# A change to a kernel

A Trainium2 kernel in raw Bass. Each change is traced through the code before it is run; then its result is given, and at the end why.

## The inputs

From the reference program:

~~~python
kernel_name = 'mk_cond_seq_d4_seqx_r4_b946c6'
~~~

The reference program's inputs, by name, type and shape:

~~~text
x: float32 [4, 512, 256]
cond_1024: float32 [4, 256]
L0_cond_norm1_w: float32 [256]
L0_cond_film1_w: float32 [256, 512]
L0_cond_film1_b: float32 [512]
L0_cond_q_w: float32 [256, 256]
L0_cond_q_b: float32 [256]
L0_cond_k_w: float32 [256, 256]
L0_cond_k_b: float32 [256]
L0_cond_v_w: float32 [256, 256]
L0_cond_v_b: float32 [256]
L0_cond_proj_w: float32 [256, 256]
L0_cond_proj_b: float32 [256]
L0_cond_norm2_w: float32 [256]
L0_cond_film2_w: float32 [256, 512]
L0_cond_film2_b: float32 [512]
L0_cond_mlp_w1: float32 [256, 1024]
L0_cond_mlp_b1: float32 [1024]
L0_cond_mlp_w2: float32 [1024, 256]
L0_cond_mlp_b2: float32 [256]
L1_cond_mat_qkv_w: float32 [768, 256]
L1_cond_q_bias: float32 [256]
L1_cond_v_bias: float32 [256]
L1_cond_scale_mul: float32 [1, 16, 1, 1]
L1_cond_proj_w: float32 [256, 256]
L1_cond_proj_b: float32 [256]
L1_cond_ada_w: float32 [1536, 256]
L1_cond_ada_b: float32 [1536]
L1_cond_fc1_w: float32 [1024, 256]
L1_cond_fc1_b: float32 [1024]
L1_cond_fc2_w: float32 [256, 1024]
L1_cond_fc2_b: float32 [256]
L2_cond_Wqkv: float32 [256, 768]
L2_cond_bqkv: float32 [768]
L2_cond_Wproj: float32 [256, 256]
L2_cond_bproj: float32 [256]
L2_cond_W1: float32 [256, 1024]
L2_cond_b1: float32 [1024]
L2_cond_W2: float32 [1024, 256]
L2_cond_b2: float32 [256]
L2_cond_Wt: float32 [256, 1536]
L2_cond_bt: float32 [1536]
L2_cond_g1: float32 [256]
L2_cond_be1: float32 [256]
L2_cond_g2: float32 [256]
L2_cond_be2: float32 [256]
L3_cond_ln_g: float32 [256]
L3_cond_ln_b: float32 [256]
L3_cond_Wg: float32 [256, 256]
L3_cond_bg: float32 [256]
L3_cond_Wb: float32 [256, 256]
L3_cond_bb: float32 [256]
L3_cond_Wqkv: float32 [768, 256]
L3_cond_bqkv: float32 [768]
L3_cond_Wp: float32 [256, 256]
L3_cond_bp: float32 [256]
L3_cond_W1: float32 [1024, 256]
L3_cond_b1: float32 [1024]
L3_cond_W2: float32 [256, 1024]
L3_cond_b2: float32 [256]
~~~

## The kernel

This version passes the check below. Parts that the changes do not touch are left out, as marked.

~~~python
from contextlib import ExitStack
import concourse.bass as bass
from concourse import mybir
F32 = mybir.dt.float32
F32R = mybir.dt.float32r
ALU = mybir.AluOpType
ACT = mybir.ActivationFunctionType
AX_X = mybir.AxisListType.X
LAYERS, BATCH, TOK, DIM, HID = 4, 4, 512, 256, 1024
HEADS, HD = 16, 16
P = 128
CH = DIM // P
TT = TOK // P
MT = HID // P
UNITS = HEADS // 4
JOBS = LAYERS * BATCH
TICKS = UNITS * TT
LEAD = 6
RING = 4
SBANKS = 3
PROBS = 8
BLK = 64
KS = 3 * HD
EPS = (1e-6, 1e-6, 1e-5, 1e-5)
SCALE = (DIM ** -0.5, 1.0, HD ** -0.5, 1.0)
C_Q, C_K, C_V, C_B1, C_MB, C_G, C_BE, N_COL = 0, 2, 4, 6, 14, 22, 26, 30
R_PB, R_FB, R_LB, POST_ROWS = 0, DIM, 2 * DIM, 3 * DIM
GATE_ROWS = 2 * DIM
LAYER_ROWS = POST_ROWS + GATE_ROWS
R_QK, R_SM, HEAD_ROWS = 0, 2 * DIM, 2 * DIM + HEADS
def layer(j):
    return j // BATCH
def batch(j):
    return j % BATCH
def multi(j):
    return layer(j) > 0
def prep(j):
    at = {t: [] for t in range(TICKS)}
    if j >= JOBS:
        return at
    at[0] += [("hT1", j, c) for c in range(CH)]
    if layer(j) == 1:
        at[2] += [("qktok", j, 0), ("qktok", j, 1)]
        at[3] += [("qkss", j, 0), ("qktok", j, 2), ("qkss", j, 1)]
        at[4] += [("qktok", j, 3), ("qkss", j, 2)]
        at[5] += [("qkss", j, 3), ("qkroot", j, 0), ("v", j, 0)]
        at[6] += [("qkrs", j, 0), ("v", j, 1), ("qknorm", j, 0), ("qknorm", j, 1)]
        at[7] += [("qknorm", j, 2), ("qknorm", j, 3)] + [(x, j, i) for i in range(2) for x in "qk"]
        at[7] += [("stack", UNITS * j, 0)]
    else:
        at[2] += [("q", j, 0)]
        at[3] += [("k", j, 0)]
        at[4] += [("q", j, 1)]
        at[5] += [("k", j, 1)]
        at[6] += [("v", j, 0), ("stack", UNITS * j, 0)]
        at[7] += [("v", j, 1)]
    at[9] += [("stack", UNITS * j + 1, 0)]
    at[12] += [("stack", UNITS * j + 2, 0)]
    return at
def post(j):
    at = {t: [] for t in range(TICKS)}
    if multi(j):
        at[1] += [("oT1", j, c) for c in range(TT)]
        at[2] += [("oT2", j, c) for c in range(CH)]
        at[3] += [("proj", j, 0)]
        at[4] += [("proj", j, 1)]
        at[5] += [("stat2", j, 0)]
        at[6] += [("norm2", j, 0)]
    if layer(j) < LAYERS - 1:
        at[7] += [("hT2", j, c) for c in range(CH)]
        for m, t in enumerate((8, 8, 9, 9, 10, 10, 11, 11)):
            at[t] += [("fc1", j, m)]
        at[10] += [("gelu", j, 0)]
        at[12] += [("gelu", j, 1)]
        for t in range(TT):
            at[12 + t] += [("fc2", j, t)]
    else:
        for t in range(TT):
            at[7 + t] += [("final", j, t)]
    return at
def spread(main, rest):
    out, n = [], 0
    for i, step in enumerate(main):
        out.append(step)
        upto = len(rest) * (i + 1) // len(main)
        out += rest[n:upto]
        n = upto
    return out + rest[n:]
def single_window(w):
    j, n = w - 1, w + 1
    hT2, fc1, fc2 = [], [], []
    if j >= 0:
        hT2 = [("hT2", j, c) for c in range(CH)]
        fc1 = [("fc1", j, m) for m in range(MT)]
        fc2 = [("fc2", j, t) for t in range(TT)]
    steps = hT2[:1] + [("scores0", w, 0)] + hT2[1:] + [("scores0", w, 1)] + fc1[:1]
    steps += [("soft0", w, 0), ("scores0", w, 2)] + fc1[1:2] + [("soft0", w, 1), ("scores0", w, 3)] + fc1[2:3]
    steps += [("soft0", w, 2)] + [("hT1", n, c) for c in range(CH)] + fc1[3:4] + [("soft0", w, 3)]
    if j >= 0:
# ... lines 100 to 106 left out
    stats = [("stat2", w, 0)]
    norms = [("norm2", w, 0)]
    if n + 1 <= BATCH + 1:
        stats += [("stat1", n + 1, 0)]
# ... lines 111 to 116 left out
    load = [("load_qkv", 1, i) for i in range(3)]
# ... lines 118 to 130 left out
    before, after = post(w - 1), prep(w + 1)
    plan, last = [], layer(w) == LAYERS - 1
# ... lines 133 to 186 left out
def mod_rows(l):
    return 2 if l < LAYERS - 1 else 1
# ... lines 189 to 210 left out
PLAN = plan_steps()
RINGED = ("hT1", "v", "qktok", "q", "k", "max", "shift", "oT1", "oT2", "proj", "hT2", "fc1",
          "fc2", "gate", "modrow", "mod", "pT0", "av0")
NTH, USE, USES = {}, {}, []
# ... lines 215 to 227 left out
PIECES = [s for s in PLAN if s[0].startswith("split")]
CUTS = [s for s in PLAN if s[0] in ("hT1", "hT2", "oT2", "av0")]
def nth(kind, a, i=0):
    return NTH[(kind, a, i)]
def use(kind, a, i=0):
    return USE[(kind, a, i)] + 1
def cond_blocks_kernel(nc, x, cond, cols, rows, wqkv, wp, w1, w2, wmod, wgate, out):
    x_v = x.rearrange("b (t p) d -> p b t d", p=P)
    out_v = out.rearrange("b (t p) d -> p b t d", p=P)
    with ExitStack() as ctx:
        def sb(name, shape, dt=F32):
            return ctx.enter_context(nc.sbuf_tensor(name, shape, dt))
        def sem(name):
            return ctx.enter_context(nc.semaphore(name))
        X = sb("X", [P, BATCH * TT, DIM])
        ident = sb("ident", [P, P])
        colv = sb("colv", [P, LAYERS, N_COL])
# ... lines 245 to 265 left out
        gates = sb("gates", [P, 2, 2 * DIM])
        tok1 = sb("tok1", [P, TT, DIM])
        tok2 = sb("tok2", [P, TT, DIM])
# ... lines 269 to 273 left out
        qk = sb("qk", [P, 4, TOK])
        sq = sb("sq", [P, TOK])
        mrow = sq[0:BATCH, :]
        qh = sb("qh", [P, 2, TOK], F32R)
        ql = sb("ql", [P, 2, TOK], F32R)
        kh = sb("kh", [P, 2, TOK], F32R)
        kl = sb("kl", [P, 2, TOK], F32R)
        SQ = [sb(f"SQ{i}", [P, 2, TOK], F32R) for i in range(4)]
        SK = [sb(f"SK{i}", [P, 2, TOK], F32R) for i in range(4)]
        VW = HEADS * (HD + 1)
        V = [sb(f"V{i}", [P, TT, VW + 16]) for i in range(2)]
# ... lines 285 to 295 left out
        ss = sb("ss", [P, TT, 2 * HEADS])
        rs = sb("rs", [P, TT, 2 * HEADS])
        rcp = sb("rcp", [P, 2, HEADS])
        nm0 = sb("nm0", [P, TT])
        nb0 = sb("nb0", [P, TT])
        sum0 = sb("sum0", [P, TT])
        rc0 = sb("rc0", [P, TT])
        ST = [ctx.enter_context(nc.psum_tensor(f"ST{i}", [P, TOK], F32)) for i in range(SBANKS)]
        AVB = ctx.enter_context(nc.psum_tensor("AVB", [P, TOK], F32))
        ring = [ctx.enter_context(nc.psum_tensor(f"ring{i}", [P, TOK], F32)) for i in range(RING)]
        def bank(kind, a, i=0):
            return ring[USE[(kind, a, i)] % RING]
        kinds = sorted({s[0] for s in PLAN if not s[0].startswith("load") and s[0] != "stack"})
        done = {k: sem("done_" + k) for k in kinds}
        pe_ring = sem("pe_ring")
        pe_scores = sem("pe_scores")
        pe_av = sem("pe_av")
        pe_s0 = sem("pe_s0")
        unit_out = sem("unit_out")
        hi_ready = sem("hi_ready")
        sq_ready = sem("sq_ready")
        var1, var2 = sem("var1"), sem("var2")
        hi_in = {k: sem("hi_" + k) for k in ("hT1", "hT2", "oT2", "av0")}
        w_hi = sem("w_hi")
        rstd1, rstd2 = sem("rstd1"), sem("rstd2")
# ... lines 321 to 323 left out
        y1, y2 = sem("y1"), sem("y2")
        stacked = [sem(f"stacked{i}") for i in range(4)]
        shifted = [sem(f"shifted{i}") for i in range(2)]
        x_in = [sem(f"x_in{b}") for b in range(BATCH)]
        cond_in, cols_in, rows_in = sem("cond_in"), sem("cols_in"), sem("rows_in")
        raw_in, in_w2 = sem("raw_in"), sem("in_w2")
        in_mod = [sem(f"in_mod{i}") for i in range(2)]
        in_gate, in_rowp, in_rowg = sem("in_gate"), sem("in_rowp"), sem("in_rowg")
        out_sem = sem("out_sem")
        dve_seq, act_seq, pool_seq = sem("dve_seq"), sem("act_seq"), sem("pool_seq")
        const_ready = sem("const_ready")
        cond_ready = sem("cond_ready")
        e_ready = sem("e_ready")
        clip_ready = sem("clip_ready")
        first_in = [sem(f"first_in{n}") for n in range(sum(s[1] == 0 for s in PIECES))]
        def STACK_IN(u):
            return 16 * 12 * ((u - UNITS * BATCH) // 4 + 1)
        def SHIFT_IN(u):
            return 16 * 2 * ((u - UNITS * BATCH) // 2 + 1)
        def slot_free(eng, u):
            if u - 4 >= UNITS * BATCH:
                eng.wait_ge(pe_scores, nth("scores", u - 4, 4 * TT - 1))
        def unit_job(u):
            return u // UNITS
        def wcond(l):
            return condS if l in (1, 2) else condT
        parts_of = {"split_qkv": (wqkv_h, wqkv_l), "split_wp": (wp_h, wp_l), "split_w1": (w1_h, w1_l)}
        def piece(kind, a, i):
            if a == 0:
                return gT[:, PIECES.index((kind, a, i)), :].rearrange("p (c n) -> p c n", c=CH)
            return raw[:, :, :]
        def whole(act, kind, a, i):
            n = CUTS.index((kind, a, i))
            if n >= 2:
                act.wait_ge(done[CUTS[n - 2][0]], nth(*CUTS[n - 2]))
            return full[:, n % 2, :]
        block = ctx.enter_context(nc.Block())
        @block.sync
        def _(sp):
            sp.dma_start(condT[:, :, :], cond.rearrange("(c p) b -> p c b", p=P)).then_inc(cond_in, 16)
            sp.dma_start(colv[:, :, :], cols).then_inc(cols_in, 16)
            sp.dma_start(X[:, 0:TT, :], x_v[:, 0]).then_inc(x_in[0], 16)
            for kind, a, i in PLAN:
# ... lines 367 to 397 left out
                elif kind == "load_gate":
# ... lines 399 to 405 left out
                    sp.dma_start(rowg[:, :], rows[r:r + GATE_ROWS].partition_broadcast(P)).then_inc(in_rowg, 16)
                elif kind == "stack":
                    j, g = divmod(a, UNITS)
                    sp.wait_ge(done["k"], nth("k", j, 1))
                    sp.wait_ge(done["q"], nth("q", j, 1))
                    slot_free(sp, a)
                    sp.wait_ge(const_ready, 1)
                    for stack, parts in ((SQ[a % 4], (qh, ql, qh)), (SK[a % 4], (kh, kh, kl))):
                        for r, part in enumerate(parts):
                            for par in range(2):
                                src = part[2 * HD * g + HD * par:2 * HD * g + HD * par + HD, :, :]
                                dst = stack[BLK * par + HD * r:BLK * par + HD * r + HD, :, :]
                                sp.dma_start(dst.bitcast(F32), src.bitcast(F32)).then_inc(stacked[a % 4], 16)
                elif kind == "shift":
                    sp.wait_ge(done["shift"], nth("shift", a))
                    for par in range(2):
                        d = SQ[a % 4][BLK * par + KS:BLK * par + KS + 1, :, :]
                        dst = bass.AP(d.tensor, d.offset, [[2 * TOK, 1], [P, 8], [1, P]]).bitcast(F32)
                        r = 32 * (a % 2) + 8 * par
                        s = cT[r:r + 8, :]
                        src = bass.AP(s.tensor, s.offset, [[P, 8], [P, 1], [1, P]]).bitcast(F32)
                        sp.dma_start(dst, s.bitcast(F32)).then_inc(shifted[a % 2], 16)
                elif kind == "final":
                    sp.wait_ge(done["final"], nth("final", a, i))
                    sp.dma_start(out_v[:, batch(a), i], tok2[:, i, :]).then_inc(out_sem, 16)
            sp.wait_ge(out_sem, 16 * BATCH * TT)
        @block.tensor
        def _(pe):
            def claim(kind, a, i):
                n = USE[(kind, a, i)]
                if n >= RING:
                    k, b, m = USES[n - RING]
                    pe.wait_ge({"proj": y1, "fc2": y2}.get(k, hi_in.get(k, done[k])), nth(k, b, m))
                return ring[n % RING]
            def product(out, stationary, moving, first, last):
                (sh, sl), (mh, ml) = stationary, moving
                pe.matmul(out, sh, mh, start=first, stop=False)
                pe.matmul(out, sh, ml, start=False, stop=False)
                return pe.matmul(out, sl, mh, start=False, stop=last)
            pe.wait_ge(const_ready, 1)
            for kind, a, i in PLAN:
                o = claim(kind, a, i) if kind in RINGED else None
                mm = None
                if kind in ("q", "k", "qktok", "v"):
                    pe.wait_ge(done["hT1"], nth("hT1", a, CH - 1))
                    pe.wait_ge(done["split_qkv"], nth("split_qkv", layer(a), 2))
                if kind == "modrow":
# ... lines 453 to 455 left out
                    for c in range(CH):
                        mm = pe.matmul(o[0:BATCH, :], wcond(a)[:, c, :], src[:, c, :],
                                       start=(c == 0), stop=(c == CH - 1))
                elif kind == "mod":
# ... lines 460 to 485 left out
                elif kind in ("q", "k"):
                    off = DIM * (kind == "k") + i * P
                    if layer(a) == 1:
                        pe.wait_ge(done["qknorm"], nth("qknorm", a, TT - 1))
                        for t in range(TT):
                            mm = pe.transpose(o[:, t * P:(t + 1) * P], qk[:, t, off:off + P], ident[:, :])
# ... lines 492 to 495 left out
                elif kind == "max":
                    if i == 0:
                        pe.wait_ge(stacked[a % 4], STACK_IN(a))
                    n, c = i % 4, i // 4
                    r = BLK * (n % 2)
# ... lines 501 to 505 left out
                elif kind == "scores":
# ... lines 507 to 509 left out
                    if t >= SBANKS:
                        pe.wait_ge(done["scores"], t + 1 - SBANKS)
                    else:
                        pe.wait_ge(exp0, BATCH * TT)
                    r = BLK * (n % 2)
                    mm = pe.matmul(ST[t % SBANKS][:, :], SK[a % 4][r:r + KS + 1, n // 2, c * P:(c + 1) * P],
                                   SQ[a % 4][r:r + KS + 1, n // 2, :], start=True, stop=True)
                    mm.then_inc(pe_scores, 1)
                    continue
                elif kind == "av":
                    j, g = divmod(a, UNITS)
# ... lines 521 to 525 left out
                    for n in range(4):
                        pe.wait_ge(done["scores"], 4 * t + n + 1)
                        h = 4 * g + n
                        mm = pe.matmul(AVB[32 * n:32 * n + 32, :], V[j % 2][:, i, (HD + 1) * h:(HD + 1) * h + 32],
                                       probs[:, (4 * t + n) % PROBS, :],
                                       start=(i == 0), stop=(i == TT - 1))
                    mm.then_inc(pe_av, 1)
                    continue
                elif kind == "scores0":
                    t = nth("scores0", a, i) - 1
                    if i == 0:
                        pe.wait_ge(done["q"], nth("q", a, 1))
                        pe.wait_ge(done["k"], nth("k", a, 1))
                    if t >= SBANKS:
                        pe.wait_ge(exp0, t + 1 - SBANKS)
                    for c in range(CH):
                        mm = pe.matmul(ST[t % SBANKS][:, :], qk[:, c, i * P:(i + 1) * P], qk[:, 2 + c, :],
                                       start=(c == 0), stop=(c == CH - 1))
                    mm.then_inc(pe_s0, 1)
                    continue
                elif kind == "pT0":
                    pe.wait_ge(done["soft0"], nth("soft0", a, i))
                    for t in range(TT):
                        mm = pe.transpose(o[:, t * P:(t + 1) * P], probs[:, i, t * P:(t + 1) * P], ident[:, :])
                elif kind == "av0":
                    pe.wait_ge(done["pT0"], nth("pT0", a, TT - 1))
                    pe.wait_ge(done["v"], nth("v", a, 1))
                    for t in range(TT):
                        mm = pe.matmul(o[:, :], V[a % 2][:, t, i * P:(i + 1) * P], oU[:, t, :],
                                       start=(t == 0), stop=(t == TT - 1))
                elif kind == "oT1":
                    pe.wait_ge(unit_out, UNITS * (a + 1 - BATCH))
                    for g in range(UNITS):
                        mm = pe.transpose(o[:, g * P:(g + 1) * P], oU[:, g, i * P:(i + 1) * P], ident[:, :])
                elif kind == "oT2":
                    pe.wait_ge(done["oT1"], nth("oT1", a, TT - 1))
                    for t in range(TT):
                        mm = pe.transpose(o[:, t * P:(t + 1) * P], tok2[:, t, i * P:(i + 1) * P], ident[:, :])
                elif kind == "proj":
                    if multi(a):
                        pe.wait_ge(done["oT2"], nth("oT2", a, CH - 1))
                    else:
# ... lines 568 to 588 left out
                if mm is not None:
                    mm.then_inc(pe_ring, 1)
        @block.scalar
        def _(act):
# ... lines 593 to 595 left out
            for kind, a, i in PLAN:
                if kind.startswith("split"):
# ... lines 598 to 601 left out
                    if a > 0:
                        last = {"split_qkv": ("v", a * BATCH - 1, 1), "split_wp": ("proj", a * BATCH - 1, 1),
                                "split_w1": ("fc1", a * BATCH - 1, MT - 1)}[kind]
                        act.wait_ge(pe_ring, use(*last))
                    act.activation(hi[:, :, DIM * i:DIM * (i + 1)], piece(kind, a, i), ACT.Copy).then_inc(w_hi, 1)
                elif kind == "headscale":
                    act.wait_ge(clip_ready, 1)
# ... lines 609 to 631 left out
                elif kind == "v":
                    act.wait_ge(pe_ring, use(kind, a, i))
                    if i == 0 and a >= 2:
                        if multi(a - 2):
                            act.wait_ge(pe_av, nth("av", UNITS * (a - 1) - 1, TT - 1))
                        else:
                            act.wait_ge(pe_ring, use("av0", a - 2, 1))
                    src = bank(kind, a, i)
                    if multi(a):
                        if layer(a) == 1 and batch(a) < 2 and i == 0:
                            act.wait_ge(done["vones"], batch(a) + 1)
                        for t in range(2):
                            dst = V[a % 2][:, 2 * i + t, 0:VW].rearrange("p (h e) -> p h e", e=HD + 1)[:, :, 0:HD]
                            ins = act.activation(dst, src[:, t * DIM:(t + 1) * DIM].rearrange("p (h d) -> p h d", d=HD),
                                                 ACT.Copy)
                        ins.then_inc(done["v"], 1)
                    else:
                        act.activation(V[a % 2][:, 2 * i:2 * i + 2, 0:DIM],
                                       src[:, :].rearrange("p (t d) -> p t d", t=2), ACT.Copy).then_inc(done["v"], 1)
                elif kind == "qkss":
                    t = nth(kind, a, i) - 1
                    act.wait_ge(done["qktok"], t + 1)
                    if t >= 1:
                        act.wait_ge(done["qkss"], t)
                    act.activation(sq[:, :], qk[:, i, :], ACT.Square).then_inc(sq_ready, 1)
                elif kind == "qkroot":
                    act.wait_ge(ss_ready, nth(kind, a))
                    act.activation(rs[:, :, :], ss[:, :, :], ACT.Sqrt).then_inc(done[kind], 1)
                elif kind in ("q", "k"):
                    l = layer(a)
                    act.wait_ge(pe_ring, use(kind, a, i))
                    col = (C_Q if kind == "q" else C_K) + i
                    if l == 0:
                        if a > 0:
                            act.wait_ge(pe_s0, nth("scores0", a - 1, TT - 1))
                        act.activation(qk[:, 2 * (kind == "k") + i, :], bank(kind, a, i)[:, :], ACT.Identity,
                                       bias=colv[:, l, col:col + 1]).then_inc(done[kind], 1)
                    else:
                        if a > BATCH:
                            for g in range(UNITS):
                                act.wait_ge(stacked[g], STACK_IN(UNITS * (a - 1) + g))
                        hi = qh if kind == "q" else kh
                        if l == 1:
                            act.activation(hi[:, i, :], bank(kind, a, i)[:, :], ACT.Copy).then_inc(hi_ready, 1)
                        else:
                            act.activation(hi[:, i, :], bank(kind, a, i)[:, :], ACT.Identity,
                                           bias=colv[:, l, col:col + 1]).then_inc(hi_ready, 1)
                elif kind == "scores":
                    n = nth("scores", a, i) - 1
                    act.wait_ge(pe_scores, n + 1)
                    if n >= PROBS:
                        act.wait_ge(pe_av, (n - PROBS) // 4 + 1)
                    elif n == 0:
                        act.wait_ge(pe_ring, use("pT0", BATCH - 1, TT - 1))
                    act.activation(probs[:, n % PROBS, :], ST[n % SBANKS][:, :], ACT.Exp,
                                   scale=SCALE[layer(unit_job(a))]).then_inc(done["scores"], 1)
                elif kind == "scores0":
                    t = nth("scores0", a, i) - 1
                    act.wait_ge(nb_ready, t + 1)
                    if t >= TT:
                        act.wait_ge(pe_ring, use("pT0", a - 1, i))
                        act.wait_ge(done["soft0"], nth("soft0", a - 1, i))
                    act.activation(probs[:, i, :], ST[t % SBANKS][:, :], ACT.Exp, bias=nb0[:, i:i + 1],
                                   scale=SCALE[0], accum_out=sum0[:, i:i + 1]).then_inc(exp0, 1)
                elif kind == "pT0":
# ... lines 697 to 699 left out
                    act.activation(oU[:, :, i * P:(i + 1) * P],
                                   bank(kind, a, i)[:, :].rearrange("p (k q) -> p k q", k=TT),
                                   ACT.Copy).then_inc(done[kind], 1)
                elif kind == "av0":
                    act.wait_ge(pe_ring, use(kind, a, i))
# ... lines 705 to 710 left out
                elif kind == "av" and i == TT - 1:
# ... lines 712 to 715 left out
                    if g == 0 and j == BATCH:
                        act.wait_ge(pe_ring, use("av0", j - 1, 1))
                    act.activation(oU[:, g, :], AVB[:, :], ACT.Copy).then_inc(unit_out, 1)
                elif kind == "oT2":
                    l = layer(a)
# ... lines 721 to 735 left out
        def _(dve):
            n_seq = [0]
            def link(ins):
                n_seq[0] += 1
                ins.then_inc(dve_seq, 1)
                dve.wait_ge(dve_seq, n_seq[0])
# ... lines 742 to 746 left out
            link(nc.vector.reciprocal(condE[:, :, :], condR[:, :, :]))
            nc.vector.tensor_tensor(condS[:, :, :], condT[:, :, :], condE[:, :, :], ALU.mult).then_inc(cond_ready, 1)
            dve.wait_ge(cols_in, 16)
            for kind, a, i in PLAN:
# ... lines 751 to 756 left out
                elif kind == "mod":
# ... lines 758 to 772 left out
                    link(nc.vector.tensor_tensor(sc, sc, be, ALU.mult))
                    nc.vector.tensor_tensor(modb[:, q, n:n + 2, :], sc, sh, ALU.add).then_inc(done["mod"], 1)
                elif kind == "fc1":
                    dve.wait_ge(pe_ring, use(kind, a, i))
# ... lines 777 to 782 left out
                    nc.vector.tensor_scalar(gT[:, i, :], bank(kind, a, i)[:, :], colv[:, layer(a), col:col + 1],
                                            None, ALU.add).then_inc(done[kind], 1)
                elif kind in ("hT1", "hT2", "oT2", "av0"):
                    dve.wait_ge(hi_in[kind], nth(kind, a, i))
# ... lines 787 to 792 left out
                elif kind == "gate":
# ... lines 794 to 798 left out
                    elif a - 2 >= BATCH:
                        dve.wait_ge(done["final"], nth("final", a - 2, TT - 1))
                    nc.vector.tensor_tensor(gates[:, a % 2, :], bank(kind, a)[:, :],
                                            rowg[:, :], ALU.add
                                            ).then_inc(done["gate"], 1)
                elif kind in ("stat1", "stat2"):
# ... lines 805 to 817 left out
                    if l == 0:
                        link(ins)
                        link(nc.vector.tensor_tensor(var[:, w, :], mv[:, w, :, 0], mv[:, w, :, 0], ALU.mult))
                        ins = nc.vector.tensor_tensor(var[:, w, :], var[:, w, :], mv[:, w, :, 1], ALU.add)
                    ins.then_inc(done[kind], 1)
                elif kind in ("norm1", "norm2"):
                    w = int(kind == "norm2")
                    l, b = layer(a), batch(a)
                    dst = tok2 if w else tok1
                    dve.wait_ge(rstd2 if w else rstd1, nth(kind, a))
                    if w:
                        if multi(a):
                            dve.wait_ge(pe_ring, use("oT2", a, CH - 1))
                        if a > 0 and not multi(a):
                            dve.wait_ge(pe_ring, use("hT2", a - 1, CH - 1))
                    elif a > 0:
                        dve.wait_ge(pe_ring, use("hT1", a - 1, CH - 1))
                    for t in range(TT):
                        if l == 0:
                            ins = nc.vector.tensor_scalar(dst[:, t, :], X[:, TT * b + t, :], rstd[:, w, t:t + 1],
                                                          None, ALU.mult)
                        else:
                            ins = nc.vector.tensor_scalar(dst[:, t, :], X[:, TT * b + t, :], mv[:, w, t, 0:1],
                                                          rstd[:, w, t:t + 1], ALU.subtract, ALU.mult)
                    ins.then_inc(done[kind], 1)
                elif kind == "qktok":
                    dve.wait_ge(pe_ring, use(kind, a, i))
                    if a == BATCH:
                        dve.wait_ge(pe_s0, nth("scores0", BATCH - 1, TT - 1))
                    else:
                        dve.wait_ge(pe_ring, use("k", a - 1, 1))
                    nc.vector.tensor_tensor(qk[:, i, :], bank(kind, a, i)[:, :], rowh[:, R_QK:R_QK + TOK],
                                            ALU.add).then_inc(done[kind], 1)
                elif kind == "qkss":
                    t = nth(kind, a, i) - 1
                    dve.wait_ge(sq_ready, t + 1)
                    if a > BATCH and i == 0:
                        dve.wait_ge(done["qkroot"], nth("qkroot", a - 1))
                    nc.vector.tensor_reduce(ss[:, i, :], sq[:, :].rearrange("p (h d) -> p h d", d=HD),
                                            AX_X, ALU.add).then_inc(done[kind], 1)
                elif kind == "qkroot":
                    dve.wait_ge(done["qkss"], nth("qkss", a, TT - 1))
                    nc.vector.tensor_scalar(ss[:, :, :], ss[:, :, :], 1e-24, None, ALU.max).then_inc(ss_ready, 1)
                elif kind == "qkrs":
                    dve.wait_ge(done["qkroot"], nth("qkroot", a))
                    link(nc.vector.reciprocal(rs[:, :, :], rs[:, :, :]))
                    dve.wait_ge(done["headscale"], 1)
                    nc.vector.tensor_tensor(rs[:, :, 0:HEADS], rs[:, :, 0:HEADS],
                                            smrow[:, :].unsqueeze(1).to_broadcast([P, TT, HEADS]), ALU.mult
                                            ).then_inc(done[kind], 1)
                elif kind == "qknorm":
                    dve.wait_ge(done["qkrs"], nth("qkrs", a))
                    r = rs[:, i, :].unsqueeze(2).to_broadcast([P, 2 * HEADS, HD])
                    v = qk[:, i, :].rearrange("p (h d) -> p h d", d=HD)
                    nc.vector.tensor_tensor(v, v, r, ALU.mult).then_inc(done[kind], 1)
                elif kind in ("q", "k"):
                    if not multi(a):
                        continue
                    l = layer(a)
                    col = (C_Q if kind == "q" else C_K) + i
                    hi, lo = (qh, ql) if kind == "q" else (kh, kl)
                    dve.wait_ge(hi_ready, (nth(kind, a, i) - nth(kind, BATCH, 0)) * 2 + 1 + (kind == "k"))
                    if l == 1:
                        nc.vector.tensor_tensor(lo[:, i, :], bank(kind, a, i)[:, :], hi[:, i, :].bitcast(F32),
                                                ALU.subtract).then_inc(done[kind], 1)
                    else:
                        nc.vector.scalar_tensor_tensor(out=lo[:, i, :], in0=bank(kind, a, i)[:, :],
                                                       scalar=colv[:, l, col:col + 1], in1=hi[:, i, :].bitcast(F32),
                                                       op0=ALU.add, op1=ALU.subtract).then_inc(done[kind], 1)
                elif kind == "max":
                    n, c = i % 4, i // 4
                    col = ((n % 2) * 2 + n // 2) * TT + c
                    dve.wait_ge(pe_ring, use(kind, a, i))
                    if i == 0 and a - 2 >= UNITS * BATCH:
                        dve.wait_ge(pe_ring, use("shift", a - 2))
                    nc.vector.tensor_reduce(m16[:, a % 2, col:col + 1], bank(kind, a, i)[:, :], AX_X, ALU.max,
                                            negate=True).then_inc(done["max"], 1)
                elif kind == "shift":
                    dve.wait_ge(pe_ring, use(kind, a))
                    if a - 2 >= UNITS * BATCH:
                        dve.wait_ge(shifted[a % 2], SHIFT_IN(a - 2))
                    nc.vector.tensor_copy(cT[32 * (a % 2):32 * (a % 2) + 16, :], bank(kind, a)[0:16, 0:P]).then_inc(done["shift"], 1)
                elif kind == "scores0":
                    t = nth(kind, a, i) - 1
                    dve.wait_ge(pe_s0, t + 1)
                    if t >= TT:
                        dve.wait_ge(exp0, t + 1 - TT)
                    link(nc.vector.tensor_reduce(nm0[:, i:i + 1], ST[t % SBANKS][:, :], AX_X, ALU.max, negate=True))
                    nc.vector.tensor_scalar(nb0[:, i:i + 1], nm0[:, i:i + 1], SCALE[0], None, ALU.mult
                                            ).then_inc(nb_ready, 1)
                elif kind == "soft0":
                    dve.wait_ge(exp0, nth(kind, a, i))
                    link(nc.vector.reciprocal(rc0[:, i:i + 1], sum0[:, i:i + 1]))
                    nc.vector.tensor_scalar(probs[:, i, :], probs[:, i, :], rc0[:, i:i + 1], None,
                                            ALU.mult).then_inc(done["soft0"], 1)
                elif kind == "oT1":
                    dve.wait_ge(pe_ring, use(kind, a, i))
                    if i == 0 and layer(a - 1) < LAYERS - 1:
                        dve.wait_ge(pe_ring, use("hT2", a - 1, CH - 1))
                    elif i == 0:
                        dve.wait_ge(out_sem, 16 * nth("final", a - 1, TT - 1))
                    b = bank(kind, a, i)[:, :].rearrange("p (h e) -> p h e", e=32)
                    link(nc.vector.reciprocal(rcp[:, i % 2, :], b[:, :, HD]))
# ... lines 921 to 923 left out
                elif kind in ("proj", "fc2"):
# ... lines 925 to 935 left out
                    else:
                        nc.vector.tensor_tensor(tmp[:, i, :], bank(kind, a, i)[:, 0:DIM], rowp[:, off:off + DIM],
                                                ALU.add).then_inc(y2, 1)
        @block.gpsimd
        def _(pool):
            n_seq = [0]
            def link(ins):
                n_seq[0] += 1
                ins.then_inc(pool_seq, 1)
                pool.wait_ge(pool_seq, n_seq[0])
            link(nc.gpsimd.memset(ident[:, :], 0.0))
            pool.wait_ge(dve_seq, 1)
            nc.gpsimd.affine_select(out=ident[:, :], in_=ident[:, :], compare_op=ALU.not_equal, fill=1.0, base=0,
                                    pattern=[[-1, P]], channel_multiplier=1).then_inc(const_ready, 1)
            for kind, a, i in PLAN:
                if kind.startswith("split"):
                    hi, lo = [w[:, :, DIM * i:DIM * (i + 1)] for w in parts_of[kind]]
                    pool.wait_ge(w_hi, PIECES.index((kind, a, i)) + 1)
                    nc.gpsimd.tensor_tensor(lo, piece(kind, a, i), hi.bitcast(F32), ALU.subtract
                                            ).then_inc(done[kind], 1)
                elif kind in ("stat1", "stat2"):
                    w, l = int(kind == "stat2"), layer(a)
                    pool.wait_ge(done[kind], nth(kind, a))
                    src = var[:, w, :] if l == 0 else mv[:, w, :, 1]
                    if a > 0:
                        pool.wait_ge(done["norm2" if w else "norm1"], nth("norm2" if w else "norm1", a - 1))
                    link(nc.gpsimd.tensor_scalar(rstd[:, w, :], src, EPS[l], None, ALU.add))
                    nc.gpsimd.tensor_tensor(rstd[:, w, :], rstd[:, w, :], mhalf[:, 0:TT], ALU.pow
                                            ).then_inc(rstd2 if w else rstd1, 1)
                elif kind in ("proj", "fc2"):
                    l, b = layer(a), batch(a)
                    n, t = (2, 2 * i) if kind == "proj" else (1, i)
                    pool.wait_ge(y1 if kind == "proj" else y2, nth(kind, a, i))
                    y = tmp[:, t:t + n, :]
                    if l in (1, 2):
                        pool.wait_ge(done["gate"], nth("gate", a))
                        off = 0 if kind == "proj" else DIM
                        g = gates[:, a % 2, off:off + DIM].unsqueeze(1).to_broadcast([P, n, DIM])
                        link(nc.gpsimd.tensor_tensor(y, y, g, ALU.mult))
                    xs = X[:, TT * b + t:TT * b + t + n, :]
                    if kind == "proj":
                        pool.wait_ge(done["norm1"], nth("norm1", a))
                    else:
                        pool.wait_ge(done["norm2"], nth("norm2", a))
                    nc.gpsimd.tensor_tensor(xs, xs, y, ALU.add).then_inc(done[kind], 1)
                    if l == LAYERS - 1 and i == 0:
                        pool.wait_ge(done["gate"], nth("gate", a))
                        gm, bt = gates[:, a % 2, 0:DIM], gates[:, a % 2, DIM:2 * DIM]
                        link(nc.gpsimd.tensor_tensor(sq[:, 0:DIM], gm, rowp[:, R_LB:R_LB + DIM], ALU.mult))
                        nc.gpsimd.tensor_tensor(gm, gm, rowp[:, R_FB:R_FB + DIM], ALU.mult)
                        link(nc.gpsimd.tensor_tensor(bt, bt, sq[:, 0:DIM], ALU.add))
                elif kind == "final":
                    l, b = layer(a), batch(a)
                    pool.wait_ge(done["norm2"], nth("norm2", a))
                    t = tok2[:, i, :]
                    link(nc.gpsimd.tensor_tensor(t, t, gates[:, a % 2, 0:DIM], ALU.mult))
                    link(nc.gpsimd.tensor_tensor(t, t, gates[:, a % 2, DIM:2 * DIM], ALU.add))
                    nc.gpsimd.tensor_tensor(t, t, X[:, TT * b + i, :], ALU.add).then_inc(done["final"], 1)
LOG100 = 4.605170185988092
def kernel(**inputs):
    import numpy as np
    import concourse.bacc as bacc
    from concourse.bass_utils import run_bass_kernel_spmd
    g = {k: np.asarray(v) for k, v in inputs.items()}
    one, zero = np.ones(DIM, np.float32), np.zeros(DIM, np.float32)
    def regroup(w):
        return w.reshape(HEADS, HD, 3, -1).transpose(2, 0, 1, 3).reshape(3 * DIM, -1)
    def parts(w, order):
        return np.concatenate([w[..., DIM * n:DIM * (n + 1)] for n in order], axis=-1)
    def by_unit(w, blocks):
        out = [w[..., DIM * n:DIM * (n + 1)] for n in range(w.shape[-1] // DIM)]
        for n in range(blocks):
            v = out[n].reshape(-1, UNITS, 2, 2, HD).transpose(0, 2, 1, 3, 4)
            out[n] = v.reshape(w.shape[:-1] + (DIM,))
        return np.concatenate(out, axis=-1)
    wqkv = np.stack([
        np.concatenate([g["L0_cond_q_w"], g["L0_cond_k_w"], g["L0_cond_v_w"]], axis=1),
        by_unit(g["L1_cond_mat_qkv_w"].T, 2), by_unit(g["L2_cond_Wqkv"], 2), by_unit(regroup(g["L3_cond_Wqkv"]).T, 2)])
    wp = np.stack([g["L0_cond_proj_w"], g["L1_cond_proj_w"].T, g["L2_cond_Wproj"], g["L3_cond_Wp"].T])
    w1 = np.stack([g["L0_cond_mlp_w1"], g["L1_cond_fc1_w"].T, g["L2_cond_W1"]])
    w2 = np.stack([g["L0_cond_mlp_w2"], g["L1_cond_fc2_w"].T, g["L2_cond_W2"]])
    ada1, adab1 = g["L1_cond_ada_w"].T, g["L1_cond_ada_b"]
    ada2, adab2 = g["L2_cond_Wt"], g["L2_cond_bt"]
# ... lines 1019 to 1047 left out
    for name, a in host.items():
        a = np.ascontiguousarray(a)
        arrays[f"in_{name}"] = a
        args.append(nc.dram_tensor(f"in_{name}", a.shape, mybir.dt.from_np(a.dtype), kind="ExternalInput").ap())
    out = nc.dram_tensor("out", (BATCH, TOK, DIM), F32, kind="ExternalOutput").ap()
# ... lines 1053 to 1056 left out
~~~

## The check

Each version is built for the chip and then run in the instruction-level simulator with its race detector on. The run must end, and the outputs must be finite and agree with the reference within bounds. A version can fail by a data race, a semaphore race, a deadlock, NaN or inf, wrong values, a read of memory that it has not written, or a refusal by the build. The simulator fills memory that was never written with NaN and refuses most reads of bytes that still belong to an earlier tile. The race detector takes semaphore waits and drains, with what follows from them, as order. Queue order serves between TensorE's matmuls and transposes, except in the row-tile case below; on another engine it does not order a compute instruction's write after an earlier compute instruction's read, whatever the distance. It also counts as data races, when nothing orders them, two engines on one PSUM bank and 32-partition quadrant, reads included; two matmuls from different row tiles of one tiling mode into one bank and quadrant; and two Pool instructions in which different Q7 cores both read or both write the same 16 partitions, the cores being counted from each operand's start partition. A wait on an engine's compute instruction covers its earlier compute instructions. Most reads of SBUF or PSUM bytes last written under another tensor's name are refused, padding included.

## Change 1, to the kernel above

~~~diff
--- before.py
+++ after.py
@@ -45,8 +45,8 @@
         at[4] += [("qktok", j, 3), ("qkss", j, 2)]
         at[5] += [("qkss", j, 3), ("qkroot", j, 0), ("v", j, 0)]
         at[6] += [("qkrs", j, 0), ("v", j, 1), ("qknorm", j, 0), ("qknorm", j, 1)]
-        at[7] += [("qknorm", j, 2), ("qknorm", j, 3)] + [(x, j, i) for i in range(2) for x in "qk"]
-        at[7] += [("stack", UNITS * j, 0)]
+        at[7] += [("qknorm", j, 2), ("qknorm", j, 3), ("q", j, 0), ("k", j, 0)]
+        at[8] += [("q", j, 1), ("k", j, 1), ("stack", UNITS * j, 0)]
     else:
         at[2] += [("q", j, 0)]
         at[3] += [("k", j, 0)]
@@ -77,6 +77,7 @@
     else:
         for t in range(TT):
             at[7 + t] += [("final", j, t)]
+            at[10 + t] += [("store", j, t)]
     return at
 def spread(main, rest):
     out, n = [], 0
@@ -305,7 +306,7 @@
         ring = [ctx.enter_context(nc.psum_tensor(f"ring{i}", [P, TOK], F32)) for i in range(RING)]
         def bank(kind, a, i=0):
             return ring[USE[(kind, a, i)] % RING]
-        kinds = sorted({s[0] for s in PLAN if not s[0].startswith("load") and s[0] != "stack"})
+        kinds = sorted({s[0] for s in PLAN if not s[0].startswith("load") and s[0] not in ("stack", "store")})
         done = {k: sem("done_" + k) for k in kinds}
         pe_ring = sem("pe_ring")
         pe_scores = sem("pe_scores")
@@ -335,6 +336,8 @@
         cond_ready = sem("cond_ready")
         e_ready = sem("e_ready")
         clip_ready = sem("clip_ready")
+        gates_ready = sem("gates_ready")
+        final_dve = sem("final_dve")
         first_in = [sem(f"first_in{n}") for n in range(sum(s[1] == 0 for s in PIECES))]
         def STACK_IN(u):
             return 16 * 12 * ((u - UNITS * BATCH) // 4 + 1)
@@ -425,8 +428,9 @@
                         s = cT[r:r + 8, :]
                         src = bass.AP(s.tensor, s.offset, [[P, 8], [P, 1], [1, P]]).bitcast(F32)
                         sp.dma_start(dst, s.bitcast(F32)).then_inc(shifted[a % 2], 16)
-                elif kind == "final":
-                    sp.wait_ge(done["final"], nth("final", a, i))
+                elif kind == "store":
+                    last = a == JOBS - 1 and i % 2
+                    sp.wait_ge(final_dve if last else done["final"], i // 2 + 1 if last else nth("final", a, i))
                     sp.dma_start(out_v[:, batch(a), i], tok2[:, i, :]).then_inc(out_sem, 16)
             sp.wait_ge(out_sem, 16 * BATCH * TT)
         @block.tensor
@@ -539,8 +543,8 @@
                     if t >= SBANKS:
                         pe.wait_ge(exp0, t + 1 - SBANKS)
                     for c in range(CH):
-                        mm = pe.matmul(ST[t % SBANKS][:, :], qk[:, c, i * P:(i + 1) * P], qk[:, 2 + c, :],
-                                       start=(c == 0), stop=(c == CH - 1))
+                        mm = product(ST[t % SBANKS][:, :], [x[:, c, i * P:(i + 1) * P] for x in (qh, ql)],
+                                     [x[:, c, :] for x in (kh, kl)], c == 0, c == CH - 1)
                     mm.then_inc(pe_s0, 1)
                     continue
                 elif kind == "pT0":
@@ -661,21 +665,17 @@
                     l = layer(a)
                     act.wait_ge(pe_ring, use(kind, a, i))
                     col = (C_Q if kind == "q" else C_K) + i
-                    if l == 0:
-                        if a > 0:
-                            act.wait_ge(pe_s0, nth("scores0", a - 1, TT - 1))
-                        act.activation(qk[:, 2 * (kind == "k") + i, :], bank(kind, a, i)[:, :], ACT.Identity,
-                                       bias=colv[:, l, col:col + 1]).then_inc(done[kind], 1)
+                    if a > BATCH:
+                        for g in range(UNITS):
+                            act.wait_ge(stacked[g], STACK_IN(UNITS * (a - 1) + g))
+                    elif a > 0:
+                        act.wait_ge(pe_s0, nth("scores0", a - 1, TT - 1))
+                    hi = qh if kind == "q" else kh
+                    if l == 1:
+                        act.activation(hi[:, i, :], bank(kind, a, i)[:, :], ACT.Copy).then_inc(hi_ready, 1)
                     else:
-                        if a > BATCH:
-                            for g in range(UNITS):
-                                act.wait_ge(stacked[g], STACK_IN(UNITS * (a - 1) + g))
-                        hi = qh if kind == "q" else kh
-                        if l == 1:
-                            act.activation(hi[:, i, :], bank(kind, a, i)[:, :], ACT.Copy).then_inc(hi_ready, 1)
-                        else:
-                            act.activation(hi[:, i, :], bank(kind, a, i)[:, :], ACT.Identity,
-                                           bias=colv[:, l, col:col + 1]).then_inc(hi_ready, 1)
+                        act.activation(hi[:, i, :], bank(kind, a, i)[:, :], ACT.Identity,
+                                       bias=colv[:, l, col:col + 1]).then_inc(hi_ready, 1)
                 elif kind == "scores":
                     n = nth("scores", a, i) - 1
                     act.wait_ge(pe_scores, n + 1)
@@ -840,11 +840,17 @@
                             ins = nc.vector.tensor_scalar(dst[:, t, :], X[:, TT * b + t, :], mv[:, w, t, 0:1],
                                                           rstd[:, w, t:t + 1], ALU.subtract, ALU.mult)
                     ins.then_inc(done[kind], 1)
+                elif kind == "final" and a == JOBS - 1 and i % 2:
+                    b, t = batch(a), tok2[:, i, :]
+                    if i == 1:
+                        dve.wait_ge(done["norm2"], nth("norm2", a))
+                        dve.wait_ge(gates_ready, 4)
+                    link(nc.vector.tensor_tensor(t, t, gates[:, a % 2, 0:DIM], ALU.mult))
+                    link(nc.vector.tensor_tensor(t, t, gates[:, a % 2, DIM:2 * DIM], ALU.add))
+                    nc.vector.tensor_tensor(t, t, X[:, TT * b + i, :], ALU.add).then_inc(final_dve, 1)
                 elif kind == "qktok":
                     dve.wait_ge(pe_ring, use(kind, a, i))
-                    if a == BATCH:
-                        dve.wait_ge(pe_s0, nth("scores0", BATCH - 1, TT - 1))
-                    else:
+                    if a > BATCH:
                         dve.wait_ge(pe_ring, use("k", a - 1, 1))
                     nc.vector.tensor_tensor(qk[:, i, :], bank(kind, a, i)[:, :], rowh[:, R_QK:R_QK + TOK],
                                             ALU.add).then_inc(done[kind], 1)
@@ -871,12 +877,10 @@
                     v = qk[:, i, :].rearrange("p (h d) -> p h d", d=HD)
                     nc.vector.tensor_tensor(v, v, r, ALU.mult).then_inc(done[kind], 1)
                 elif kind in ("q", "k"):
-                    if not multi(a):
-                        continue
                     l = layer(a)
                     col = (C_Q if kind == "q" else C_K) + i
                     hi, lo = (qh, ql) if kind == "q" else (kh, kl)
-                    dve.wait_ge(hi_ready, (nth(kind, a, i) - nth(kind, BATCH, 0)) * 2 + 1 + (kind == "k"))
+                    dve.wait_ge(hi_ready, (nth(kind, a, i) - 1) * 2 + 1 + (kind == "k"))
                     if l == 1:
                         nc.vector.tensor_tensor(lo[:, i, :], bank(kind, a, i)[:, :], hi[:, i, :].bitcast(F32),
                                                 ALU.subtract).then_inc(done[kind], 1)
@@ -983,11 +987,14 @@
                         gm, bt = gates[:, a % 2, 0:DIM], gates[:, a % 2, DIM:2 * DIM]
                         link(nc.gpsimd.tensor_tensor(sq[:, 0:DIM], gm, rowp[:, R_LB:R_LB + DIM], ALU.mult))
                         nc.gpsimd.tensor_tensor(gm, gm, rowp[:, R_FB:R_FB + DIM], ALU.mult)
-                        link(nc.gpsimd.tensor_tensor(bt, bt, sq[:, 0:DIM], ALU.add))
+                        nc.gpsimd.tensor_tensor(bt, bt, sq[:, 0:DIM], ALU.add).then_inc(gates_ready, 1)
                 elif kind == "final":
+                    if a == JOBS - 1 and i % 2:
+                        continue
                     l, b = layer(a), batch(a)
                     pool.wait_ge(done["norm2"], nth("norm2", a))
                     t = tok2[:, i, :]
+                    pool.wait_ge(gates_ready, b + 1)
                     link(nc.gpsimd.tensor_tensor(t, t, gates[:, a % 2, 0:DIM], ALU.mult))
                     link(nc.gpsimd.tensor_tensor(t, t, gates[:, a % 2, DIM:2 * DIM], ALU.add))
                     nc.gpsimd.tensor_tensor(t, t, X[:, TT * b + i, :], ALU.add).then_inc(done["final"], 1)
~~~

### Trace

1. Hunks, in order.
 - `prep`: layer 1's `("q", j, 1)`, `("k", j, 1)` and the first `stack` move from tick 7 to tick 8.
 - `post`: adds `("store", j, t)` at ticks 10 to 13 of the last layer.
 - `kinds`: excludes `store` from the `done` semaphores.
 - New semaphores `gates_ready` and `final_dve`.
 - SP: the output DMA moves from `final` to `store`; odd tiles of job 15 wait on `final_dve`, others on `done["final"]`.
 - PE `scores0`: three-product form from `qh, ql, kh, kl` instead of `qk`.
 - ACT `q`/`k`: layer 0 also writes `qh`/`kh` and increments `hi_ready`.
 - DVE: takes `final` for odd tiles of job 15; `qktok` loses its `pe_s0` wait; `q`/`k` run for all layers with a new `hi_ready` count.
 - Pool: `gates_ready` replaces a `link`; odd `final` tiles of job 15 are skipped; the other tiles wait on `gates_ready`.

2. Tick changes. `q0, k0` at 7 and `q1, k1, stack` at 8 keep the order q0, k0, q1, k1, stack. The stack's waits `nth("k", j, 1)` and `nth("q", j, 1)` refer to earlier entries. `qktok` of the next job waits `use("k", a - 1, 1)`, the last transpose reading `qk`. The tick move itself makes no hole. The plan builders (`single_window`, `multi_window`, `plan_steps`) are partly left out.

3. Layer 0 `qh`/`kh` write against the previous read. For jobs 1 to 4 ACT waits `pe_s0` at `nth("scores0", a - 1, TT - 1)`, so job 4 waits for 16, the last `scores0` matmul of job 3. DVE writes `ql`/`kl` after `hi_ready`, which follows that ACT wait. From job 5 the `stacked` waits serve. All four operand tensors are covered.

4. Was the dropped `pe_s0` wait in `qktok` still needed? It protected `qk` from `scores0` readers. `scores0` no longer names `qk`, and ACT no longer writes it in layer 0. For a = 4 no earlier `qk` writer or reader is printed, so nothing is exposed.

5. `hi_ready` count. With order q0, k0, q1, k1 per job, ACT's increments are 1, 2, 3, 4. DVE waits `(nth - 1) * 2 + 1` for q: 1, then 3; for k: 2, then 4. Job 4's first q has nth 9 and waits 17, after 16 increments from jobs 0 to 3. The order in layer 0's first and single windows rests partly on left-out lines, so nothing is claimed beyond `prep`'s order.

6. `scores0` data and banks. PE waits `done["q"]` and `done["k"]`, now incremented by DVE after `lo`; DVE had waited for ACT's `hi`, so both halves are ordered. `product` starts the group only at c = 0 on the first matmul and stops only on the last, into one ST bank, and the ST reuse wait on `exp0` is untouched. DVE reads the ring bank only after ACT's read, and `claim` waits `done["q"]`/`done["k"]`, now the later of the two reads. The DVE operation takes one PSUM tensor and one SBUF tensor, and `cols_in` was waited for earlier on DVE.

7. Gates on Pool. Does `sq[:, 0:DIM]` or `gm` lose order with the removed `link`? `gates_ready` is incremented by the `bt` add once per job 12 to 15, giving 1 to 4. Every Pool `final` waits `b + 1`, and a wait on an engine's compute instruction covers its earlier compute instructions, so `gm`, `bt` and the `sq` read are covered. The next job's `sq` write on Pool follows those `final` waits.

8. DVE `final`, job 15, i = 1 and 3. It waits `done["norm2"]` and `gates_ready` 4. `tok2[:, 1, :]` and `tok2[:, 3, :]` are disjoint from Pool's tiles 0 and 2. Each of its steps is linked, and `final_dve` rises to 1, then 2. SP waits `i // 2 + 1`, which is 1 for i = 1 and 2 for i = 3. Those numbers agree.

9. `done["final"]` for the even tiles of job 15. `nth` counts from one (`t = nth("scores0", a, i) - 1` is used as a zero-based index). `post` issues `final` at ticks 7, 8, 9, 10 for i = 0 to 3. Jobs 12, 13 and 14 give nth 1 to 12. Job 15 gives 13, 14, 15, 16, because the skipped tiles are still `final` entries of PLAN. The lines that fill `NTH` are left out, but the diff does not alter them.

10. Increments of `done["final"]`. Pool runs four in each of jobs 12 to 14, reaching 12. In job 15, i = 0 makes 13; i = 1 hits `continue`; i = 2 makes 14; i = 3 hits `continue`. DVE increments `final_dve`, not this semaphore. The final value is 14.

11. SP at the stores of job 15: i = 0 waits 13, met. i = 1 waits `final_dve` 1, met. i = 2 has `last` = 0 and waits `done["final"]` at `nth("final", 15, 2)` = 15, while the maximum is 14. No later printed instruction adds one. SP stops there, the stores of tiles 2 and 3 are never issued, and the closing `out_sem` wait of 16 * 16 = 256 stays at 14 * 16 = 224.

12. Other users of these counts. DVE `oT1` waits `out_sem` at `16 * nth("final", a - 1, TT - 1)`, at most 192 for a = 15; jobs 12 to 14 store all their tiles, so this is met, and it keeps `tok2` from being overwritten while a store reads it. The `gate` wait on `done["final"]` reaches back to job 13 at most, value 8. Only the last job is short.

13. Weighing. No unordered access was found in the moved reads or writes. The wait for 15 against a ceiling of 14 does not depend on timing, given the printed order of `final` steps. The forecast is a run that stops with SP waiting at the store of job 15, tile 2; the remaining doubt is the left-out plan order.

Verdict before the run: it deadlocks (chance of passing: 5 in 100).

### Result

The version deadlocked.

~~~text
DeadlockException: Deadlock detected!
simulate(): machine quiescent with 5 timeline(s) still parked — deadlock:
  Core 0: SP is stuck at I-1079 (DMACopy, kernel.py:434): done_final (Sem104) is 14 and must be >= 15. Everything found on this core that adds to it has run; PL I-18377 (TensorTensor, kernel.py:1000) is the last in program order.
  Core 0: PL is stuck at I-18392 (EventSemaphore, just after kernel.py:1000): barrier_Pool_Activation_PE_DVE_SP_gather (Sem96) is 3 and must be >= 4. SP I-18389 (Drain, just after kernel.py:434) would add 1, but comes 3 instructions after I-1079, where SP is stuck.
  Core 0: DVE is stuck at I-18388 (EventSemaphore, just after kernel.py:850): barrier_Pool_Activation_PE_DVE_SP_release (Sem97) is 0 and must be >= 1. PL I-18393 (EventSemaphore) would add 4, but comes 1 instruction after I-18392, where PL is stuck.
  Core 0: PE is stuck at I-18386 (EventSemaphore, just after kernel.py:448): barrier_Pool_Activation_PE_DVE_SP_release (Sem97) is 0 and must be >= 1. PL I-18393 (EventSemaphore) would add 4, but comes 1 instruction after I-18392, where PL is stuck.
  Core 0: ACT is stuck at I-18384 (EventSemaphore, just after kernel.py:727): barrier_Pool_Activation_PE_DVE_SP_release (Sem97) is 0 and must be >= 1. PL I-18393 (EventSemaphore) would add 4, but comes 1 instruction after I-18392, where PL is stuck.
~~~

## Trying a fix

Steps 10 and 11 found this. SP's I-1079 at kernel.py:434 is the store of job 15, tile 2: `nth("final", a, i)` asks 15, while Pool's I-18377 left `done_final` at 14. The other four timelines only follow through the closing barrier.

~~~diff
--- before.py
+++ after.py
@@ -431,5 +431,6 @@
                 elif kind == "store":
                     last = a == JOBS - 1 and i % 2
-                    sp.wait_ge(final_dve if last else done["final"], i // 2 + 1 if last else nth("final", a, i))
+                    skipped = i // 2 if a == JOBS - 1 else 0
+                    sp.wait_ge(final_dve if last else done["final"], i // 2 + 1 if last else nth("final", a, i) - skipped)
                     sp.dma_start(out_v[:, batch(a), i], tok2[:, i, :]).then_inc(out_sem, 16)
             sp.wait_ge(out_sem, 16 * BATCH * TT)
~~~

The even tiles of job 15 now wait for 13 and 14, exactly the counts that Pool's adds on those tiles reach; odd tiles keep `final_dve` 1 and 2. Jobs 12 to 14 are unchanged. All 16 stores can then raise `out_sem` to 256. No storage or instruction is added. What remains is a race or a wrong value that the deadlock hid, perhaps resting on left-out lines around `qh` and `kh`. Chance of passing: 88 in 100.

The patched version passed the check.

The pass confirms that waits of 13 and 14 let SP issue the stores of job 15's even tiles, and that no race or wrong value lay behind the deadlock in the simulator; the patched version was not run on a chip. The patch cures the fault: each even store still waits for its own tile's last Pool add, with no added order. It gives up no part of the change, and DVE keeps the odd tiles.

## Why change 1 failed

The rule, from the code's counts and the runs: a wait must not ask for more increments than are ever made. Before the change Pool incremented `done["final"]` for all four tiles of every last-layer job, so the plan index and the count agreed. The Trainium skill's page on debugging hangs lists unsatisfiable semaphore waits as a cause of hangs, so the failing version would be expected to hang on a chip too (not run there).

The trace in hindsight. The forecast was right. Steps 9 to 11 decided it, and they hold. Step 8 is false in one detail, "Each of its steps is linked": two of the three DVE instructions are linked, and the third increments `final_dve` instead. Step 9 leaned on left-out lines that fill `NTH`, and step 5 on the plan order. The message settles the count for tile 2; the pass of the patched version supports the `hi_ready` order in the simulator, and with it the operand and gate ordering.

To carry over. When a change moves some steps of a kind to another engine with its own semaphore, recount every remaining wait on the old semaphore against the increments that are left, since an index taken from the plan still counts the moved steps.
